# Layer-norm statistics of the attention prologue shared between VectorE and ScalarE, with the first projections moved one block earlier

A Trainium2 kernel in raw Bass, reviewed for correctness before it was run.

## The reference

~~~python
import numpy as np
import jax
import jax.numpy as jnp
def _softmax(x, axis=-1):
    return jax.nn.softmax(x, axis=axis)
def _gelu(x):
    return jax.nn.gelu(x, approximate=True)
def _silu(x):
    return jax.nn.silu(x)
def _sigmoid(x):
    return jax.nn.sigmoid(x)
def _layernorm(x, axis=-1, eps=1e-05):
    m = jnp.mean(x, axis=axis, keepdims=True)
    v = jnp.var(x, axis=axis, keepdims=True)
    return (x - m) / jnp.sqrt(v + eps)
def _scatter_add(tgt, idx, src, axis=0):
    return tgt.at[idx].add(src)
def _segment_sum(src, seg, n):
    return jax.ops.segment_sum(src, seg, n)
kernel_name = 'mk_recurrent_d1_jaxref_r4_53a5fc'
def setup_inputs(seed: int=0):
    np.random.seed(seed)
    _w = jnp.asarray
    def _L0_attn_setup():
        import jax, jax.numpy as jnp
        import numpy as np
        B, S, HID = (2, 512, 512)
        H, D, K = (16, 128, 4)
        ROPE_BASE = 1000000.0
        EPS_NORM = 1e-06
        def _silu(u):
            return u * jax.nn.sigmoid(u)
        def _causal_dwconv(x_bsc, w_ck):
            C, Kw = w_ck.shape
            y = jax.lax.conv_general_dilated(x_bsc.transpose(0, 2, 1), w_ck[:, None, :], (1,), [(Kw - 1, 0)], dimension_numbers=('NCH', 'OIH', 'NCH'), feature_group_count=C)
            return y.transpose(0, 2, 1)
        def _lag(u, s):
            if s == 0:
                return u
            pad = [(0, 0), (s, 0)] + [(0, 0)] * (u.ndim - 2)
            return jnp.pad(u, pad)[:, :u.shape[1]]
        key = jax.random.key(seed)
        ks = jax.random.split(key, 12)
        p = lambda k, shape: jax.random.normal(k, shape, jnp.float32) * 0.02
        x = jax.random.normal(ks[0], (B, S, HID), jnp.float32)
        return {'x': x, 'Wq': p(ks[1], (HID, H * D)), 'Wk': p(ks[2], (HID, H * D)), 'Wv': p(ks[3], (HID, H * D)), 'Wz': p(ks[4], (HID, H * D)), 'Wa': p(ks[5], (HID, H)), 'Wb': p(ks[6], (HID, H)), 'conv_q_w': p(ks[7], (H * D, K)), 'conv_k_w': p(ks[8], (H * D, K)), 'conv_v_w': p(ks[9], (H * D, K)), 'norm_w': jnp.ones((H * D,), jnp.float32), 'Wout': p(ks[10], (H * D, HID))}
    _L0_attn_in = _L0_attn_setup()
    def _L0_ffn_setup():
        import jax, jax.numpy as jnp
        import numpy as np
        @jax.custom_vjp
        def ste_sign(x):
            return jnp.sign(x)
        def _ste_fwd(x):
            return (jnp.sign(x), None)
        def _ste_bwd(_, g):
            return (g,)
        ste_sign.defvjp(_ste_fwd, _ste_bwd)
        D_MODEL = 512
        D_HIDDEN = 2048
        key = jax.random.key(seed)
        k_x, k_up, k_dn = jax.random.split(key, 3)
        x = jax.random.normal(k_x, (2, 512, D_MODEL), dtype=jnp.float32)
        up_weight = jax.random.normal(k_up, (D_HIDDEN, D_MODEL), dtype=jnp.float32) * 0.02
        down_weight = jax.random.normal(k_dn, (D_MODEL, D_HIDDEN), dtype=jnp.float32) * 0.02
        up_scale = jnp.ones((D_HIDDEN,), dtype=jnp.float32)
        down_scale = jnp.ones((D_MODEL,), dtype=jnp.float32)
        output_scale = jnp.ones((1,), dtype=jnp.float32)
        return {'x': x, 'up_weight': up_weight, 'down_weight': down_weight, 'up_scale': up_scale, 'down_scale': down_scale, 'output_scale': output_scale}
    _L0_ffn_in = _L0_ffn_setup()
    _d = {'L0_attn_x': _L0_attn_in['x'], 'L0_attn_Wq': _L0_attn_in['Wq'], 'L0_attn_Wk': _L0_attn_in['Wk'], 'L0_attn_Wv': _L0_attn_in['Wv'], 'L0_attn_Wz': _L0_attn_in['Wz'], 'L0_attn_Wa': _L0_attn_in['Wa'], 'L0_attn_Wb': _L0_attn_in['Wb'], 'L0_attn_conv_q_w': _L0_attn_in['conv_q_w'], 'L0_attn_conv_k_w': _L0_attn_in['conv_k_w'], 'L0_attn_conv_v_w': _L0_attn_in['conv_v_w'], 'L0_attn_norm_w': _L0_attn_in['norm_w'], 'L0_attn_Wout': _L0_attn_in['Wout'], 'L0_ffn_up_weight': _L0_ffn_in['up_weight'], 'L0_ffn_down_weight': _L0_ffn_in['down_weight'], 'L0_ffn_up_scale': _L0_ffn_in['up_scale'], 'L0_ffn_down_scale': _L0_ffn_in['down_scale'], 'L0_ffn_output_scale': _L0_ffn_in['output_scale']}
    _x0 = _d['L0_attn_x']
    _d['L0_attn_x'] = jax.random.normal(jax.random.fold_in(jax.random.key(seed), 1), (1, 2048, 512), dtype=_x0.dtype)
    del _x0
    return _d
def reference(L0_attn_x, L0_attn_Wq, L0_attn_Wk, L0_attn_Wv, L0_attn_Wz, L0_attn_Wa, L0_attn_Wb, L0_attn_conv_q_w, L0_attn_conv_k_w, L0_attn_conv_v_w, L0_attn_norm_w, L0_attn_Wout, L0_ffn_up_weight, L0_ffn_down_weight, L0_ffn_up_scale, L0_ffn_down_scale, L0_ffn_output_scale):
    def _L0_attn_ref(x, Wq, Wk, Wv, Wz, Wa, Wb, conv_q_w, conv_k_w, conv_v_w, norm_w, Wout):
        import jax, jax.numpy as jnp
        import numpy as np
        B, S, HID = (2, 512, 512)
        H, D, K = (16, 128, 4)
        ROPE_BASE = 1000000.0
        EPS_NORM = 1e-06
        def _silu(u):
            return u * jax.nn.sigmoid(u)
        def _causal_dwconv(x_bsc, w_ck):
            C, Kw = w_ck.shape
            y = jax.lax.conv_general_dilated(x_bsc.transpose(0, 2, 1), w_ck[:, None, :], (1,), [(Kw - 1, 0)], dimension_numbers=('NCH', 'OIH', 'NCH'), feature_group_count=C)
            return y.transpose(0, 2, 1)
        def _lag(u, s):
            if s == 0:
                return u
            pad = [(0, 0), (s, 0)] + [(0, 0)] * (u.ndim - 2)
            return jnp.pad(u, pad)[:, :u.shape[1]]
        Bc, Sc, _ = x.shape
        q = _silu(x @ Wq)
        k = _silu(x @ Wk)
        v = _silu(x @ Wv)
        z = x @ Wz
        a = x @ Wa
        b = x @ Wb
        q = _causal_dwconv(q, conv_q_w)
        k = _causal_dwconv(k, conv_k_w)
        v = _causal_dwconv(v, conv_v_w)
        q = q.reshape(Bc, Sc, H, D)
        k = k.reshape(Bc, Sc, H, D)
        v = v.reshape(Bc, Sc, H, D)
        inv = 1.0 / ROPE_BASE ** (jnp.arange(0, D, 2, dtype=jnp.float32) / D)
        fr = jnp.arange(Sc, dtype=jnp.float32)[:, None] * inv[None, :]
        cos = jnp.concatenate([jnp.cos(fr), jnp.cos(fr)], -1)[None, :, None, :]
        sin = jnp.concatenate([jnp.sin(fr), jnp.sin(fr)], -1)[None, :, None, :]
        def rot_half(u):
            u1, u2 = jnp.split(u, 2, axis=-1)
            return jnp.concatenate([-u2, u1], axis=-1)
        q = q * cos + rot_half(q) * sin
        k = k * cos + rot_half(k) * sin
        q = q / jnp.maximum(jnp.linalg.norm(q, axis=-1, keepdims=True), 1e-12)
        k = k / jnp.maximum(jnp.linalg.norm(k, axis=-1, keepdims=True), 1e-12)
        scale = 1.0 / D ** 0.5
        out = jnp.zeros_like(v)
        for s in range(K):
            k_s = _lag(k, s)
            v_s = _lag(v, s)
            a_s = _lag(a, s)
            attn = jnp.einsum('bshd,bshd->bsh', q, k_s) * scale
            gate = jax.nn.sigmoid(a_s * b)
            out = out + (attn * gate)[..., None] * v_s
        out = out.reshape(Bc, Sc, H * D)
        rms = jax.lax.rsqrt(jnp.mean(out * out, axis=-1, keepdims=True) + EPS_NORM)
        out = out * rms * norm_w * _silu(z)
        return out @ Wout
    def _L0_ffn_ref(x, up_weight, down_weight, up_scale, down_scale, output_scale):
        import jax, jax.numpy as jnp
        import numpy as np
        @jax.custom_vjp
        def ste_sign(x):
            return jnp.sign(x)
        def _ste_fwd(x):
            return (jnp.sign(x), None)
        def _ste_bwd(_, g):
            return (g,)
        ste_sign.defvjp(_ste_fwd, _ste_bwd)
        D_MODEL = 512
        D_HIDDEN = 2048
        up_w = ste_sign(up_weight)
        down_w = ste_sign(down_weight)
        hidden = jnp.einsum('bsd,hd->bsh', x, up_w) * up_scale
        hidden = jax.nn.relu(hidden)
        out = jnp.einsum('bsh,dh->bsd', hidden, down_w) * down_scale
        return out * output_scale
    x = L0_attn_x
    xn = _layernorm(x, axis=-1)
    s = _L0_attn_ref(xn, L0_attn_Wq, L0_attn_Wk, L0_attn_Wv, L0_attn_Wz, L0_attn_Wa, L0_attn_Wb, L0_attn_conv_q_w, L0_attn_conv_k_w, L0_attn_conv_v_w, L0_attn_norm_w, L0_attn_Wout)
    g = _silu(_L0_ffn_ref(xn, L0_ffn_up_weight, L0_ffn_down_weight, L0_ffn_up_scale, L0_ffn_down_scale, L0_ffn_output_scale))
    x = x + s * g
    return x
_drawn_inputs = setup_inputs
def setup_inputs(seed=0):
    import zlib
    import numpy as np
    out = dict(_drawn_inputs(seed))
    spreads = {'L0_attn_norm_w': (1.0, 0.2),
     'L0_ffn_up_scale': (1.0, 0.2),
     'L0_ffn_down_scale': (1.0, 0.2)}
    factors = {}
    for name, (base, spread) in spreads.items():
        noise = np.random.default_rng([zlib.crc32(name.encode()), seed]).standard_normal(out[name].shape)
        drawn = base * np.exp(spread * noise) if base else spread * noise
        out[name] = jnp.asarray(drawn.astype(out[name].dtype))
    for name, factor in factors.items():
        out[name] = (out[name] * factor).astype(out[name].dtype)
    return out
~~~

## The kernel before

This version passed the check below.

Parts that the change does not touch are left out, as marked.

~~~python
import concourse.bass as bass
from concourse import mybir
from contextlib import ExitStack
def gated_recurrent_block_kernel(
    nc: bass.Bass,
    x: bass.AP,
    wq: bass.AP,
    wk: bass.AP,
    wv: bass.AP,
    wz: bass.AP,
    wa: bass.AP,
    wb: bass.AP,
    conv_q: bass.AP,
    conv_k: bass.AP,
    conv_v: bass.AP,
    norm_w: bass.AP,
    wout: bass.AP,
    up_t: bass.AP,
    down_t: bass.AP,
    up_scale: bass.AP,
    down_scale: bass.AP,
    output_scale: bass.AP,
# ... lines 23 to 26 left out
):
    fp32 = mybir.dt.float32
    f32r = mybir.dt.float32r
    ALU = mybir.AluOpType
    ACT = mybir.ActivationFunctionType
    P = 128
    S, HID = x.shape
    KT = HID // P
    HD = wq.shape[1]
    D = P
    H = HD // D
    FH = up_t.shape[1]
    FT = FH // P
    CH = 512
    G = S // CH
    BC = CH // P
    NB = S // P
    LAGS = 4
    HALO = LAGS - 1
    TAPS = 4
    BW = P + LAGS
    AB = 2 * H
    LN_EPS, RMS_EPS, NORM_FLOOR = 1e-5, 1e-6, 1e-24
    SCALE = float(D) ** -0.5
    C_ID, C_SEL, C_HALO, C_BAND, C_PER = 0, P, 2 * P, 3 * P, 3 * P + BW
    o_scratch = nc.dram_tensor("o_scratch", [HD, S], fp32).ap()
# ... lines 53 to 57 left out
    with top:
        def sb(name, shape, dt=fp32, at=top):
            return at.enter_context(nc.sbuf_tensor(name, shape, dt))
        def sem(name, at=top):
            return at.enter_context(nc.semaphore(name))
# ... lines 63 to 72 left out
        WG = 2
        up_raw = sb("up_raw", [P, 2, KT, WG * P])
        down_raw = sb("down_raw", [P, 2, WG, HID])
        up_in = [sem(f"up_in{i}") for i in range(2)]
        down_in = [sem(f"down_in{i}") for i in range(2)]
# ... lines 78 to 84 left out
        SQ_EARLY = 2 * BC
# ... lines 86 to 95 left out
        banks = [top.enter_context(nc.psum_tensor(f"bank{i}", [P, 512], fp32)) for i in range(4)]
        pair = top.enter_context(nc.psum_tensor("bank45", [P, 1024], fp32))
        banks2 = [top.enter_context(nc.psum_tensor(f"bank{i}", [P, 512], fp32)) for i in (6, 7)]
# ... lines 99 to 113 left out
def attention(nc, env):
    (fp32, f32r, ALU, ACT, P, S, HID, KT, H, D, CH, G, BC, NB, LAGS, HALO, TAPS, BW, AB, SCALE, LN_EPS,
     NORM_FLOOR, sb, sem, wait) = (
        env[n] for n in ("fp32", "f32r", "ALU", "ACT", "P", "S", "HID", "KT", "H", "D", "CH", "G", "BC", "NB",
                         "LAGS", "HALO", "TAPS", "BW", "AB", "SCALE", "LN_EPS", "NORM_FLOOR", "sb", "sem",
                         "wait"))
    (const, neg_half, x_hi, x_lo, sq_sum, ident, sel_own, sel_next, band, period, banks, pair, banks2, cw, gate0,
# ... lines 121 to 127 left out
    NC = H * G
    HALF = D // 2
    with ExitStack() as ctx:
# ... lines 131 to 140 left out
        sel_r = sb("sel_r", [P, 2, P], f32r, at=ctx)
        gate_k = sb("gate_k", [P, G, BC, LAGS], at=ctx)
        gates = sb("gates", [P, BC, LAGS], at=ctx)
        coef = sb("coef", [P, 2, BC, BW], at=ctx)
        v_tok = sb("v_tok", [P, NB, D], at=ctx)
        z_act = sb("z_act", [P, 2, CH], at=ctx)
        out_sq = sb("out_sq", [P, CH], at=ctx)
        o_buf = sb("o_buf", [P, 2, CH], at=ctx)
        bank_qv, bank_kz = banks[0], banks[1]
        bank_tqv, bank_tk = banks[2], banks[3]
        bank_out, bank_rq = banks2
        scores = pair[:, :].rearrange("p (b n) -> p b n", b=BC)[:, :, 0:BW]
        def flat(t, dims):
            return t if dims == 2 else t.rearrange("p a b -> p (a b)" if dims == 3 else "p a b c -> p (a b c)")
        homes = (flat(up_raw[:, :, :, :], 4), flat(down_raw[:, :, :, :], 4), flat(v_tok[:, :, :], 3),
                 rot["k"][:, :])
        xt = [home.rearrange("p (b d) -> p b d", b=BC) for home in homes]
        spare = flat(coef[:, :, :, :], 4)
        stats = spare[:, 0:6 * NB].rearrange("p (b n) -> p b n", b=NB)
        mean_var = spare[:, 6 * NB:8 * NB].rearrange("p (b n) -> p b n", b=NB)
        rstd = spare[:, 8 * NB:9 * NB]
        ab_raw, ab_hi, ab_lo = raw["z"], w_hi["z"], w_lo["z"]
        ab_t = rot["q"][0:AB, 0:S]
        ab = out_sq[:, :].rearrange("p (b n) -> p b n", b=NB)
        bx = flat(v_tok[:, :, :], 3)[:, 0:(NB + 1) * H * LAGS].rearrange(
            "p (b h r) -> p b h r", b=NB + 1, h=H)
        turn_banks = (banks[2][:, :], banks[3][:, :], pair[:, 0:CH], pair[:, CH:2 * CH])
        ab_banks = (banks2[0][:, :], banks2[1][:, :])
        bank_ab, pick_banks = pair[:, 0:CH], (pair[:, CH:2 * CH], banks2[0][:, :])
        HALF_NB = NB // 2
        const_in = sem("const_in", ctx)
        x_in = [sem(f"x_in{i}", ctx) for i in range(BC + G - 1)]
        small_in = sem("small_in", ctx)
        ab_zeroed = sem("ab_zeroed", ctx)
        root_set = sem("root_set", ctx)
        ab_in = sem("ab_in", ctx)
        stats_done = sem("stats_done", ctx)
        moments = sem("moments", ctx)
        var_eps = sem("var_eps", ctx)
        rstd_done = sem("rstd_done", ctx)
        normed = sem("normed", ctx)
        turned_x = sem("turned_x", ctx)
        hi_done = sem("hi_done", ctx)
        lo_done = sem("lo_done", ctx)
        abw_hi = sem("abw_hi", ctx)
        abw_lo = sem("abw_lo", ctx)
        ab_proj = sem("ab_proj", ctx)
        abt_done = sem("abt_done", ctx)
        ab_turned = sem("ab_turned", ctx)
        ab_done = sem("ab_done", ctx)
        bx_done = sem("bx_done", ctx)
        picked = sem("picked", ctx)
        prod_done = sem("prod_done", ctx)
        tanh_done = sem("tanh_done", ctx)
        gate_done = sem("gate_done", ctx)
        tables_in = sem("tables_in", ctx)
        cleared = sem("cleared", ctx)
        proj_done = {n: sem(f"proj_done_{n}", ctx) for n in "qkvz"}
        silu_done = {n: sem(f"silu_done_{n}", ctx) for n in "qkv"}
        tap_done = {n: sem(f"tap_done_{n}", ctx) for n in "qkv"}
# ... lines 201 to 225 left out
        def back(h, g, k):
            h2, g2 = (h, g - k) if g >= k else (h - 1, g - k + G)
            if isinstance(h2, int) and not 0 <= h2 < H:
                return None
            return h2, g2
        def schedule(eng, step):
# ... lines 232 to 248 left out
        def _(sp):
            def load_x(g):
                sp.dma_start(xt[g], x_view[:, g * BC:(g + 1) * BC, :]).then_inc(x_in[BC + g - 1], 16)
            x_view = env["x"].rearrange("(b p) d -> p b d", p=P)
            for b in range(BC):
                sp.dma_start(xt[0][:, b, :], x_view[:, b, :]).then_inc(x_in[b], 16)
                if b == 0:
                    sp.dma_start(const[:, :], env["masks"]).then_inc(const_in, 16)
# ... lines 257 to 277 left out
            def step(h, g):
                c = h * G + g
                if not is_last(h):
                    if g == 0:
                        for n in "qkv":
                            load_weights(n, h + 1)
                    if g == 2:
                        load_weights("z", h + 1)
                if not (isinstance(h, int) and h >= H):
                    for n in "qk":
                        wait(sp, conv_done[n], 3 * c + 3)
                        wait(sp, rope_done[n], 3 * (c - 1))
                        for to, frm in ((0, HALF), (HALF, 0)):
                            sp.dma_start(swapped[n][to:to + HALF, g % 2, :], y[n][frm:frm + HALF, g % 2, :]
                                         ).then_inc(swap_in[n][g % 2], 16)
                if at := back(h, g, 3):
                    h3, g3 = at
                    wait(sp, o_done, c - 2)
                    sp.dma_start(o_scratch[bass.ds(h3 * D, D), cols(g3)], o_buf[:, g3 % 2, :]
                                 ).then_inc(o_stored[g3 % 2], 16)
            for i in range(2):
                env["load_ffn_weights"](sp, i)
            schedule(sp, step)
        @block.gpsimd
        def _(pool):
            def root_of_variance(b):
                pool.wait_ge(moments, b + 1)
                nc.gpsimd.tensor_scalar(rstd[:, b:b + 1], mean_var[:, b, 1:2], LN_EPS, None, ALU.add
                                        ).then_inc(var_eps, 1)
                pool.wait_ge(var_eps, b + 1)
                nc.gpsimd.tensor_tensor(rstd[:, b:b + 1], rstd[:, b:b + 1], neg_half[:, b:b + 1], ALU.pow
                                        ).then_inc(rstd_done, 1)
            nc.gpsimd.memset(neg_half[:, :], -0.5).then_inc(root_set, 1)
            nc.gpsimd.memset(ab_raw[:, :, :], 0.0).then_inc(ab_zeroed, 1)
            pool.wait_ge(root_set, 1)
            for b in range(BC):
                root_of_variance(b)
            nc.gpsimd.memset(ones[:, :], 1.0).then_inc(ones_set, 1)
            for n in "qkv":
                nc.gpsimd.memset(u[n][:, 0, 0:HALO], 0.0).then_inc(cleared, 1)
            nc.gpsimd.memset(rot["q"][:, S:S + LAGS], 0.0).then_inc(cleared, 1)
            nc.gpsimd.memset(rq_parts[:, NB, :, :].bitcast(fp32), 0.0).then_inc(cleared, 1)
            nc.gpsimd.memset(sq_sum[:, :], 0.0).then_inc(cleared, 1)
            def split_lo(n, h):
                wait(pool, whi_done[n], h + 1)
                nc.gpsimd.tensor_tensor(w_lo[n][:, :, :], raw[n][:, :, :], w_hi[n][:, :, :].bitcast(fp32),
                                        ALU.subtract).then_inc(wlo_done[n], 1)
            for b in range(BC, NB):
                root_of_variance(b)
                if b == 2 * BC - 1:
                    pool.wait_ge(abw_hi, 1)
                    nc.gpsimd.tensor_tensor(ab_lo[:, :, :], ab_raw[:, :, :], ab_hi[:, :, :].bitcast(fp32),
                                            ALU.subtract).then_inc(abw_lo, 1)
                if b in (BC + 1, 2 * BC + 1, 3 * BC + 1):
                    split_lo("qkv"[b // BC - 1], 0)
            split_lo("z", 0)
            pool.wait_ge(const_in, 16)
            pool.wait_ge(gate_done, 2)
            def step(h, g):
                c = h * G + g
                if at := back(h, g, 1):
                    h1, g1 = at
                    blocks = slice(g1 * BC, (g1 + 1) * BC)
                    wait(pool, floor_done, c)
                    nc.gpsimd.tensor_tensor(rnorm[:, g1 % 2, :], norms[:, g1 % 2, :],
                                            neg_half[:, 0:2 * BC], ALU.pow).then_inc(root_done, 1)
                    wait(pool, root_done, c)
                    wait(pool, rq_done, c - 1)
                    spread = (rnorm[:, g1 % 2, 0:BC][:, :, None].broadcast_to([P, BC, LAGS]),
                              period[:, None, :].broadcast_to([P, BC, LAGS]))
                    nc.gpsimd.tensor_tensor(rq_x[:, :, :], *spread, ALU.mult).then_inc(rq_spread, 1)
                    wait(pool, rq_picked, c - 3)
                    nc.gpsimd.tensor_tensor(rq_parts[:, blocks, 0, :], *spread, ALU.mult).then_inc(rq_spread, 1)
                    wait(pool, rq_spread, 2 * c)
                    nc.gpsimd.tensor_tensor(rq_parts[:, blocks, 1, :], rq_x[:, :, :],
                                            rq_parts[:, blocks, 0, :].bitcast(fp32), ALU.subtract
                                            ).then_inc(rq_done, 1)
                    wait(pool, gates_done, c - 3)
                    nc.gpsimd.tensor_tensor(
                        gate_k[:, g1, :, :], gate0[:, blocks, bass.ds(h1 * LAGS, LAGS)],
                        rnorm[:, g1 % 2, BC:2 * BC][:, :, None].broadcast_to([P, BC, LAGS]),
                        ALU.mult).then_inc(rnorm_done, 1)
                if g == 1 and back(h, g, 0) and not (isinstance(h, int) and h == 0):
                    split_lo("z", h)
                if g == 3 and not is_last(h):
                    for n in "qkv":
                        split_lo(n, h + 1)
            schedule(pool, step)
        @block.scalar
        def _(act):
            def ab_out(g):
                act.wait_ge(ab_proj, g + 1)
                nc.scalar.activation(ab_t[:, g * CH:(g + 1) * CH], ab_banks[g % 2][0:AB, :], ACT.Copy
                                     ).then_inc(abt_done, 1)
            act.wait_ge(const_in, 16)
            nc.scalar.activation(sel_r[:, :, :].rearrange("p a n -> p (a n)"), const[:, P:3 * P], ACT.Copy
                                 ).then_inc(sel_done, 1)
            for b in range(NB):
                if b == BC:
                    act.wait_ge(ab_in, 32)
                    nc.scalar.activation(ab_hi[:, :, :], ab_raw[:, :, :], ACT.Copy).then_inc(abw_hi, 1)
                act.wait_ge(turned_x, b + 1)
                nc.scalar.activation(x_hi[:, :, b * P:(b + 1) * P],
                                     turn_banks[b % 4].rearrange("p (t n) -> p t n", t=KT),
                                     ACT.Copy).then_inc(hi_done, 1)
                if b % 3 == 2 and b // 3 < 3:
                    n = "qkv"[b // 3]
                    act.wait_ge(raw_in[n], 16)
                    nc.scalar.activation(w_hi[n][:, :, :], raw[n][:, :, :], ACT.Copy).then_inc(whi_done[n], 1)
                if b == 3 * BC:
                    ab_out(0)
            ab_out(1)
            act.wait_ge(small_in, 16 * 5)
            act.wait_ge(cleared, 6)
            def split_hi(n, h, c):
                wait(act, raw_in[n], 16 * (h + 1))
                wait(act, proj_done[n], c + 1)
                nc.scalar.activation(w_hi[n][:, :, :], raw[n][:, :, :], ACT.Copy).then_inc(whi_done[n], 1)
            def silu_and_tap(n, bank, h, g, c):
                wait(act, proj_done[n], c + 1)
                wait(act, conv_done[n], 3 * (c - 1))
                nc.scalar.activation(u[n][:, g % 2, HALO:], bank[:, :], ACT.Silu).then_inc(silu_done[n], 1)
                wait(act, conv_done[n], 3 * c)
                wait(act, silu_done[n], 2 * c + 1)
                if n == "v":
                    wait(act, turned_v, c - 1)
                else:
                    wait(act, rope_done[n], 3 * (c - 1))
                    wait(act, turned_qk, c - 1)
                if g < G - 1:
                    nc.scalar.activation(u[n][:, (g + 1) % 2, 0:HALO], bank[:, CH - HALO:CH], ACT.Silu
                                         ).then_inc(silu_done[n], 1)
                else:
                    nc.scalar.activation(u[n][:, 0, 0:HALO], rot["q"][:, S:S + HALO], ACT.Copy
                                         ).then_inc(silu_done[n], 1)
                nc.scalar.activation(y[n][:, g % 2, :], u[n][:, g % 2, 0:CH], ACT.Copy,
                                     scale=cw[n][:, bass.ds(h * TAPS, 1)]).then_inc(tap_done[n], 1)
            silu_and_tap("q", bank_qv, 0, 0, 0)
# ... lines 416 to 418 left out
            act.wait_ge(raw_in["z"], 16)
            nc.scalar.activation(w_hi["z"][:, :, :], raw["z"][:, :, :], ACT.Copy).then_inc(whi_done["z"], 1)
            def step(h, g):
                c = h * G + g
                front = back(h, g, 0)
                if at := back(h, g, 1):
# ... lines 425 to 427 left out
                    for i, bank in enumerate((bank_tqv, bank_tk)):
                        for b in range(BC):
                            block_of = bank[:, b * P:(b + 1) * P]
                            last = nc.scalar.activation(block_of, block_of, ACT.Square,
                                                        accum_out=norms[:, g1 % 2, i * BC + b:i * BC + b + 1])
                    last.then_inc(norms_done, 1)
                if front and not is_start(h, g):
                    silu_and_tap("q", bank_qv, h, g, c)
                    silu_and_tap("k", bank_kz, h, g, c)
                if at := back(h, g, 1):
# ... lines 438 to 440 left out
                    nc.scalar.activation(v_tok[:, g1 * BC:(g1 + 1) * BC, :],
                                         bank_tqv[:, :].rearrange("p (b d) -> p b d", b=BC),
                                         ACT.Copy).then_inc(v_tok_done, 1)
                if g == 3 and not is_last(h):
                    split_hi("q", h + 1, c)
                if front:
                    silu_and_tap("v", bank_qv, h, g, c)
                if g == 3 and not is_last(h):
                    split_hi("k", h + 1, c)
                    split_hi("v", h + 1, c)
                if back(h, g, 3):
                    wait(act, out_done, c - 2)
                    wait(act, sq_added, c - 3)
                    nc.scalar.activation(out_sq[:, :], bank_out[:, :], ACT.Square).then_inc(out_sq_done, 1)
                if is_start(h, g - 1):
                    for i in range(2):
                        part = gate0[:, i * HALF_NB:(i + 1) * HALF_NB, :]
                        act.wait_ge(prod_done, i + 1)
                        nc.scalar.activation(part, part, ACT.Tanh, scale=0.5).then_inc(tanh_done, 1)
                if at := back(h, g, 2):
                    g2 = at[1]
                    wait(act, proj_done["z"], c - 1)
                    wait(act, o_done, c - 3)
                    nc.scalar.activation(z_act[:, g2 % 2, :], bank_kz[:, :], ACT.Silu).then_inc(z_done, 1)
                if g == 1 and front and not (isinstance(h, int) and h == 0):
                    split_hi("z", h, c - 2)
            schedule(act, step)
        @block.vector
        def _(dve):
            def moments_of(b):
                if b < BC:
                    dve.wait_ge(x_in[b], 16)
                elif b % BC == 0:
                    dve.wait_ge(x_in[BC - 1 + b // BC], 16)
                nc.vector.bn_stats(stats[:, b, :], xt[b // BC][:, b % BC, :]).then_inc(stats_done, 1)
                dve.wait_ge(stats_done, b + 1)
                nc.vector.bn_aggr(mean_var[:, b, :], stats[:, b, :]).then_inc(moments, 1)
            def normalize(b):
                part = xt[b // BC][:, b % BC, :]
                dve.wait_ge(rstd_done, b + 1)
                nc.vector.tensor_scalar(part, part, mean_var[:, b, 0:1], rstd[:, b:b + 1],
                                        ALU.subtract, ALU.mult).then_inc(normed, 1)
            def x_low(b):
                dve.wait_ge(hi_done, b + 1)
                nc.vector.tensor_tensor(
                    x_lo[:, :, b * P:(b + 1) * P], turn_banks[b % 4].rearrange("p (t n) -> p t n", t=KT),
                    x_hi[:, :, b * P:(b + 1) * P].bitcast(fp32), ALU.subtract).then_inc(lo_done, 1)
            for b in range(NB + 4):
                if b < NB:
                    moments_of(b)
                if 2 <= b < NB + 2:
                    normalize(b - 2)
                if b >= 4:
                    x_low(b - 4)
            def conv_tap(n, i, h, g, c):
                if i == 1:
                    wait(dve, tap_done[n], c + 1)
                else:
                    wait(dve, conv_done[n], 3 * c + i - 1)
                nc.vector.scalar_tensor_tensor(
                    y[n][:, g % 2, :], u[n][:, g % 2, i:i + CH], cw[n][:, bass.ds(h * TAPS + i, 1)],
                    y[n][:, g % 2, :], ALU.mult, ALU.add).then_inc(conv_done[n], 1)
            def rope(n, i, g, c):
                to, sw = rot[n][:, cols(g)], swapped[n][:, g % 2, :]
                if i == 0:
                    wait(dve, conv_done[n], 3 * c + 3)
                    wait(dve, scores_done, c - 3)
                    op = nc.vector.tensor_tensor(to, y[n][:, g % 2, :], cos[:, cols(g)], ALU.mult)
                elif i == 1:
                    wait(dve, swap_in[n][g % 2], 32 * (c // 2 + 1) if isinstance(c, int) else
                         c * 16 + (32 if g % 2 == 0 else 16))
                    op = nc.vector.tensor_tensor(sw, sw, sin[:, cols(g)], ALU.mult)
                else:
                    wait(dve, rope_done[n], 3 * c + 2)
                    op = nc.vector.tensor_tensor(to, to, sw, ALU.add)
                op.then_inc(rope_done[n], 1)
            def step(h, g):
                c = h * G + g
                if at := back(h, g, 1):
                    g1 = at[1]
                    wait(dve, norms_done, c)
                    nc.vector.tensor_scalar(norms[:, g1 % 2, :], norms[:, g1 % 2, :], NORM_FLOOR, None, ALU.max
                                            ).then_inc(floor_done, 1)
                if back(h, g, 0):
# ... lines 525 to 527 left out
                if is_start(h, g):
# ... lines 529 to 533 left out
                    for r in range(LAGS):
                        nc.vector.tensor_scalar(bx[:, 0:NB, :, r], ab[:, :, H:AB], period[:, r:r + 1], None, ALU.mult
                                                ).then_inc(bx_done, 1)
                if is_start(h, g - 1):
                    for i in range(2):
                        blocks = slice(i * HALF_NB, (i + 1) * HALF_NB)
                        dve.wait_ge(picked, i + 1)
                        nc.vector.tensor_tensor(
                            gate0[:, blocks, :].rearrange("p b (h r) -> p b h r", h=H),
                            pick_banks[i].rearrange("p (b h r) -> p b h r", b=HALF_NB, h=H),
                            ab[:, blocks, 0:H][:, :, :, None].broadcast_to([P, HALF_NB, H, LAGS]),
                            ALU.mult).then_inc(prod_done, 1)
                if is_start(h, g):
                    dve.wait_ge(tables_in, 32)
# ... lines 548 to 556 left out
                if is_start(h, g - 1):
                    for i in range(2):
                        part = gate0[:, i * HALF_NB:(i + 1) * HALF_NB, :]
                        dve.wait_ge(tanh_done, i + 1)
                        nc.vector.tensor_scalar(part, part, 1.0, 0.5 * SCALE, ALU.add, ALU.mult
                                                ).then_inc(gate_done, 1)
                at2, at3 = back(h, g, 2), back(h, g, 3)
                if at2:
# ... lines 565 to 568 left out
                    nc.vector.tensor_reduce(gates[:, :, :], parts.rearrange("p b k r -> p b r k"),
                                            mybir.AxisListType.X, ALU.add).then_inc(rq_joined, 1)
                    wait(dve, rq_joined, c - 1)
                    wait(dve, rnorm_done, c - 1)
                    nc.vector.tensor_tensor(gates[:, :, :], gates[:, :, :], gate_k[:, g2, :, :], ALU.mult
                                            ).then_inc(gates_done, 1)
                    wait(dve, scores_done, c - 1)
                    wait(dve, out_done, c - 2)
                    wait(dve, gates_done, c - 1)
                    nc.vector.tensor_tensor(
                        w.rearrange("p b (a r) -> p b a r", r=LAGS),
                        scores.rearrange("p b (a r) -> p b a r", r=LAGS),
                        gates[:, :, None, :].broadcast_to([P, BC, BW // LAGS, LAGS]),
                        ALU.mult).then_inc(gated, 1)
                if at3:
                    h3, g3 = at3
                    wait(dve, out_sq_done, c - 2)
                    wait(dve, z_done, c - 2)
                    wait(dve, o_stored[g3 % 2], 16 * ((c - 3) // 2) if isinstance(c, int) else
                         8 * (c - 3) - (8 if g3 % 2 else 0))
                    nc.vector.scalar_tensor_tensor(o_buf[:, g3 % 2, :], bank_out[:, :],
                                                   nw_sb[:, bass.ds(h3, 1)], z_act[:, g3 % 2, :],
                                                   ALU.mult, ALU.mult).then_inc(o_done, 1)
                if at2:
                    wait(dve, gated, c - 1)
                    nc.vector.tensor_tensor(w, w, band[:, None, :].broadcast_to([P, BC, BW]), ALU.mult
                                            ).then_inc(coef_done, 1)
                if at3:
                    nc.vector.tensor_tensor(sq_sum[:, cols(g3)], sq_sum[:, cols(g3)], out_sq[:, :], ALU.add
                                            ).then_inc(sq_added, 1)
            schedule(dve, step)
        @block.tensor
        def _(pe):
            def turn_x(b):
                pe.wait_ge(normed, b + 1)
                wait(pe, lo_done, b - 3)
                for t in range(KT):
                    last = nc.tensor.transpose(turn_banks[b % 4][:, t * P:(t + 1) * P],
                                               xt[b // BC][:, b % BC, t * P:(t + 1) * P], ident)
                last.then_inc(turned_x, 1)
            TERMS = 3 * KT
            def project_ab(g, terms=range(TERMS)):
                if terms[0] == 0:
                    pe.wait_ge(abw_lo, 1)
                    pe.wait_ge(lo_done, (g + 1) * BC)
                    wait(pe, abt_done, g - 1)
                for i in terms:
                    w, part = ((ab_hi, x_hi), (ab_lo, x_hi), (ab_hi, x_lo))[i // KT]
                    last = nc.tensor.matmul(ab_banks[g % 2], w[:, i % KT, :], part[:, i % KT, cols(g)],
                                            start=(i == 0), stop=(i == TERMS - 1))
                if terms[-1] == TERMS - 1:
                    last.then_inc(ab_proj, 1)
            def project(n, bank, h, g, c, terms=range(TERMS)):
                if terms[0] == 0:
                    wait(pe, wlo_done[n], h + 1)
                for i in terms:
                    w, part = ((w_hi, x_hi), (w_lo, x_hi), (w_hi, x_lo))[i // KT]
                    last = nc.tensor.matmul(bank[:, :], w[n][:, i % KT, :], part[:, i % KT, cols(g)],
                                            start=(i == 0), stop=(i == TERMS - 1))
                if terms[-1] == TERMS - 1:
                    last.then_inc(proj_done[n], 1)
            pe.wait_ge(const_in, 16)
            for b in range(NB):
                turn_x(b)
                half = range(b % 2 * TERMS // 2, (b % 2 + 1) * TERMS // 2)
                if b // 2 == BC:
                    pe.wait_ge(lo_done, BC)
                    project("q", bank_qv, 0, 0, 0, half)
                elif b // 2 == BC + 1:
                    project_ab(0, half)
                elif b // 2 == BC + 2:
                    project("k", bank_kz, 0, 0, 0, half)
                elif b // 2 == BC + 3:
                    project_ab(1, half)
            project_ab(2)
            project_ab(3)
            pe.wait_ge(cleared, 6)
            def turn_v(g1, c):
                wait(pe, norms_done, c)
                wait(pe, conv_done["v"], 3 * c)
                for b in range(BC):
                    last = nc.tensor.transpose(bank_tqv[:, b * P:(b + 1) * P],
                                               y["v"][:, g1 % 2, b * P:(b + 1) * P], ident)
                last.then_inc(turned_v, 1)
            def sum_values(g3, c):
                wait(pe, coef_done, c - 2)
                wait(pe, v_tok_done, c - 2)
                wait(pe, o_done, c - 3)
                if g3 > 0:
                    nc.tensor.matmul(bank_out[:, 0:LAGS], v_tok[:, g3 * BC - 1, :],
                                     coef[:, (g3 - 1) % 2, BC - 1, P:BW], start=True, stop=False,
                                     skip_group_check=True)
                for b in range(BC):
                    width = BW if b < BC - 1 else P
                    last = nc.tensor.matmul(bank_out[:, b * P:b * P + width], v_tok[:, g3 * BC + b, :],
                                            coef[:, g3 % 2, b, 0:width], start=(b == 0 and g3 == 0),
                                            stop=(b == BC - 1), skip_group_check=True)
                last.then_inc(out_done, 1)
            def step(h, g):
# ... lines 668 to 670 left out
                if at1:
# ... lines 672 to 679 left out
                    last.then_inc(turned_qk, 1)
                if front and not is_start(h, g):
                    wait(pe, silu_done["v"], 2 * c)
                    project("q", bank_qv, h, g, c)
                if is_start(h, g - 1):
                    pe.wait_ge(bx_done, LAGS + 1)
                    for i in range(2):
# ... lines 687 to 690 left out
                        nc.tensor.matmul(pick_banks[i], sel_next, after, start=False, stop=True
                                         ).then_inc(picked, 1)
                if front and not is_start(h, g):
                    wait(pe, z_done, c - 2)
                    project("k", bank_kz, h, g, c)
# ... lines 696 to 708 left out
                if at2:
                    if front:
                        wait(pe, silu_done["k"], 2 * c + 2)
                    else:
                        wait(pe, z_done, c - 2)
                    project("z", bank_kz, at2[0], at2[1], c - 2)
                if at1 and not front:
                    turn_v(at1[1], c)
                if at3 and not front:
                    if not at2:
                        pe.wait_ge(ones_set, 1)
                        pe.wait_ge(sq_added, NC - BC + SQ_EARLY // BC)
                        sum_squares(bank_tk, range(SQ_EARLY))
                    sum_values(at3[1], c)
                if at2:
                    g2 = at2[1]
                    ahead = 1 if g2 < G - 1 else 0
                    wait(pe, rq_done, c - 1 + ahead)
                    wait(pe, gates_done, c - 2)
# ... lines 728 to 743 left out
def ffn_and_output(nc, env):
    (fp32, f32r, ALU, ACT, P, S, HID, KT, H, D, HD, FT, CH, G, BC, NB, RMS_EPS, sb, sem, wait) = (
        env[n] for n in ("fp32", "f32r", "ALU", "ACT", "P", "S", "HID", "KT", "H", "D", "HD", "FT", "CH", "G",
                         "BC", "NB", "RMS_EPS", "sb", "sem", "wait"))
# ... lines 748 to 752 left out
    g_scratch = nc.dram_tensor("g_scratch", [S, HID], fp32).ap().rearrange("(b p) d -> p b d", p=P)
    x_view = env["x"].rearrange("(b p) d -> p b d", p=P)
    out_view = env["out"].rearrange("(b p) d -> p b d", p=P)
    WR = 4
    with ExitStack() as ctx:
# ... lines 758 to 871 left out
        @block.gpsimd
        def _(pool):
            pool.wait_ge(mean_done, 1)
            nc.gpsimd.tensor_tensor(rms[:, :], mean_sq[:, :], neg_half[:, 0:NB], ALU.pow).then_inc(rms_done, 1)
        @block.scalar
        def _(act):
# ... lines 878 to 885 left out
            def wout_hi(a, t):
                nc.scalar.activation(wo_tile(x_hi, a, t), wo_raw[:, t, :], ACT.Copy).then_inc(wo_hi_done, 1)
            def hidden(n, j, wout=None):
                i = n * FT + j
                if wout is not None:
# ... lines 891 to 896 left out
                wait(act, down_done, i - 1)
                nc.scalar.activation(hid_hi[:, j % 2, :], relu[:, j % 2, :], ACT.Copy).then_inc(hid_hi_done, 1)
                if wout is not None:
                    wout_hi(n - 1, wout)
# ... lines 901 to 904 left out
            def out_chunk(n):
                for h in range(H):
# ... lines 907 to 913 left out
                    else:
                        wait(act, proj_used, n * H + h - 1)
                    nc.scalar.activation(o_hi[:, h % 2, :], o_raw[:, h % WR, :], ACT.Copy).then_inc(o_hi_done, 1)
                    if is_first(n) and 1 <= h <= BC:
                        silu_g(G - 1, [h - 1])
# ... lines 919 to 934 left out
        def _(dve):
# ... lines 936 to 953 left out
            def finish(n, b, sums, last=False):
# ... lines 955 to 962 left out
                nc.vector.scalar_tensor_tensor(
                    y_out[:, b, :], sums[b], rms[:, bass.ds(n * BC + b, 1)], g_res[:, b, :],
                    ALU.mult, ALU.mult).then_inc(acc_read, 1)
                wait(dve, acc_read, (G + n) * BC + b + 1)
                nc.vector.tensor_tensor(y_out[:, b, :], y_out[:, b, :], x_res[:, b, :], ALU.add
# ... lines 968 to 990 left out
            nc.vector.tensor_scalar(
                mean_sq[:, :], bank_sq[:, 0:2 * NB].rearrange("p (b r) -> p b r", r=2)[:, :, 0],
                1.0 / HD, RMS_EPS, ALU.mult, ALU.add).then_inc(mean_done, 1)
            dve.wait_ge(scaled, 1)
            for j in range(FT):
# ... lines 996 to 1092 left out
def kernel(**inputs):
# ... lines 1094 to 1119 left out
    for name, a in arrays.items():
        a = np.ascontiguousarray(a)
        feed[f"in_{name}"] = a
        args[name] = nc.dram_tensor(f"in_{name}", a.shape, mybir.dt.from_np(a.dtype), kind="ExternalInput").ap()
    args["out"] = nc.dram_tensor("out_y", (seq, hid), mybir.dt.float32, kind="ExternalOutput").ap()
# ... lines 1125 to 1128 left out
~~~

## The change

The prologue normalises sixteen blocks of x, and VectorE carried all the statistics. The change gives blocks 5, 7, 9, 11, 13 and 15 to ScalarE. A Copy with an accumulator sums x, GpSimd turns the sum into minus the mean, and a Square with that bias and an accumulator sums the squared deviations. GpSimd then forms rstd as before, and VectorE adds the negated mean instead of subtracting it. TensorE starts its interleaved q, ab and k projections one block sooner.

~~~diff
--- before.py
+++ after.py
@@ -158,8 +158,11 @@
         spare = flat(coef[:, :, :, :], 4)
         stats = spare[:, 0:6 * NB].rearrange("p (b n) -> p b n", b=NB)
         mean_var = spare[:, 6 * NB:8 * NB].rearrange("p (b n) -> p b n", b=NB)
         rstd = spare[:, 8 * NB:9 * NB]
+        AHEAD = BC + 1
+        by_act = [b for b in range(NB) if b >= AHEAD and (b - AHEAD) % 2 == 0]
+        unused = y["v"]
         ab_raw, ab_hi, ab_lo = raw["z"], w_hi["z"], w_lo["z"]
         ab_t = rot["q"][0:AB, 0:S]
         ab = out_sq[:, :].rearrange("p (b n) -> p b n", b=NB)
         bx = flat(v_tok[:, :, :], 3)[:, 0:(NB + 1) * H * LAGS].rearrange(
@@ -175,8 +178,11 @@
         root_set = sem("root_set", ctx)
         ab_in = sem("ab_in", ctx)
         stats_done = sem("stats_done", ctx)
         moments = sem("moments", ctx)
+        x_summed = sem("x_summed", ctx)
+        minus_mean = sem("minus_mean", ctx)
+        squares_summed = sem("squares_summed", ctx)
         var_eps = sem("var_eps", ctx)
         rstd_done = sem("rstd_done", ctx)
         normed = sem("normed", ctx)
         turned_x = sem("turned_x", ctx)
@@ -300,18 +306,30 @@
             schedule(sp, step)
         @block.gpsimd
         def _(pool):
             def root_of_variance(b):
-                pool.wait_ge(moments, b + 1)
-                nc.gpsimd.tensor_scalar(rstd[:, b:b + 1], mean_var[:, b, 1:2], LN_EPS, None, ALU.add
-                                        ).then_inc(var_eps, 1)
+                before = len([i for i in by_act if i < b])
+                if b in by_act:
+                    pool.wait_ge(squares_summed, before + 1)
+                    nc.gpsimd.tensor_scalar(rstd[:, b:b + 1], mean_var[:, b, 1:2], 1.0 / HID, LN_EPS,
+                                            ALU.mult, ALU.add).then_inc(var_eps, 1)
+                else:
+                    pool.wait_ge(moments, b + 1 - before)
+                    nc.gpsimd.tensor_scalar(rstd[:, b:b + 1], mean_var[:, b, 1:2], LN_EPS, None, ALU.add
+                                            ).then_inc(var_eps, 1)
                 pool.wait_ge(var_eps, b + 1)
                 nc.gpsimd.tensor_tensor(rstd[:, b:b + 1], rstd[:, b:b + 1], neg_half[:, b:b + 1], ALU.pow
                                         ).then_inc(rstd_done, 1)
+            def mean_from_sum(i):
+                mean = mean_var[:, by_act[i], 0:1]
+                pool.wait_ge(x_summed, i + 1)
+                nc.gpsimd.tensor_scalar(mean, mean, -1.0 / HID, None, ALU.mult).then_inc(minus_mean, 1)
             nc.gpsimd.memset(neg_half[:, :], -0.5).then_inc(root_set, 1)
             nc.gpsimd.memset(ab_raw[:, :, :], 0.0).then_inc(ab_zeroed, 1)
             pool.wait_ge(root_set, 1)
             for b in range(BC):
+                if b == BC - 1:
+                    mean_from_sum(0)
                 root_of_variance(b)
             nc.gpsimd.memset(ones[:, :], 1.0).then_inc(ones_set, 1)
             for n in "qkv":
                 nc.gpsimd.memset(u[n][:, 0, 0:HALO], 0.0).then_inc(cleared, 1)
@@ -322,8 +340,10 @@
                 wait(pool, whi_done[n], h + 1)
                 nc.gpsimd.tensor_tensor(w_lo[n][:, :, :], raw[n][:, :, :], w_hi[n][:, :, :].bitcast(fp32),
                                         ALU.subtract).then_inc(wlo_done[n], 1)
             for b in range(BC, NB):
+                if b + 2 in by_act and b > BC:
+                    mean_from_sum(by_act.index(b + 2))
                 root_of_variance(b)
                 if b == 2 * BC - 1:
                     pool.wait_ge(abw_hi, 1)
                     nc.gpsimd.tensor_tensor(ab_lo[:, :, :], ab_raw[:, :, :], ab_hi[:, :, :].bitcast(fp32),
@@ -371,16 +391,36 @@
                                      ).then_inc(abt_done, 1)
             act.wait_ge(const_in, 16)
             nc.scalar.activation(sel_r[:, :, :].rearrange("p a n -> p (a n)"), const[:, P:3 * P], ACT.Copy
                                  ).then_inc(sel_done, 1)
+            def sum_x(i):
+                b = by_act[i]
+                if i > 0:
+                    act.wait_ge(x_summed, i)
+                act.wait_ge(x_in[BC - 1 + b // BC], 16)
+                nc.scalar.activation(unused[:, 0, :], xt[b // BC][:, b % BC, :], ACT.Copy,
+                                     accum_out=mean_var[:, b, 0:1]).then_inc(x_summed, 1)
+            def sum_squares_of_x(i):
+                b = by_act[i]
+                if i > 0:
+                    act.wait_ge(squares_summed, i)
+                act.wait_ge(minus_mean, i + 1)
+                nc.scalar.activation(unused[:, 1, :], xt[b // BC][:, b % BC, :], ACT.Square,
+                                     bias=mean_var[:, b, 0:1], accum_out=mean_var[:, b, 1:2]
+                                     ).then_inc(squares_summed, 1)
             for b in range(NB):
+                stats_next = b + AHEAD in by_act
+                if stats_next:
+                    sum_x(by_act.index(b + AHEAD))
                 if b == BC:
                     act.wait_ge(ab_in, 32)
                     nc.scalar.activation(ab_hi[:, :, :], ab_raw[:, :, :], ACT.Copy).then_inc(abw_hi, 1)
                 act.wait_ge(turned_x, b + 1)
                 nc.scalar.activation(x_hi[:, :, b * P:(b + 1) * P],
                                      turn_banks[b % 4].rearrange("p (t n) -> p t n", t=KT),
                                      ACT.Copy).then_inc(hi_done, 1)
+                if stats_next:
+                    sum_squares_of_x(by_act.index(b + AHEAD))
                 if b % 3 == 2 and b // 3 < 3:
                     n = "qkv"[b // 3]
                     act.wait_ge(raw_in[n], 16)
                     nc.scalar.activation(w_hi[n][:, :, :], raw[n][:, :, :], ACT.Copy).then_inc(whi_done[n], 1)
@@ -467,27 +507,29 @@
             schedule(act, step)
         @block.vector
         def _(dve):
             def moments_of(b):
+                i = b - len([a for a in by_act if a < b])
                 if b < BC:
                     dve.wait_ge(x_in[b], 16)
                 elif b % BC == 0:
                     dve.wait_ge(x_in[BC - 1 + b // BC], 16)
                 nc.vector.bn_stats(stats[:, b, :], xt[b // BC][:, b % BC, :]).then_inc(stats_done, 1)
-                dve.wait_ge(stats_done, b + 1)
+                dve.wait_ge(stats_done, i + 1)
                 nc.vector.bn_aggr(mean_var[:, b, :], stats[:, b, :]).then_inc(moments, 1)
             def normalize(b):
                 part = xt[b // BC][:, b % BC, :]
                 dve.wait_ge(rstd_done, b + 1)
                 nc.vector.tensor_scalar(part, part, mean_var[:, b, 0:1], rstd[:, b:b + 1],
-                                        ALU.subtract, ALU.mult).then_inc(normed, 1)
+                                        ALU.add if b in by_act else ALU.subtract, ALU.mult
+                                        ).then_inc(normed, 1)
             def x_low(b):
                 dve.wait_ge(hi_done, b + 1)
                 nc.vector.tensor_tensor(
                     x_lo[:, :, b * P:(b + 1) * P], turn_banks[b % 4].rearrange("p (t n) -> p t n", t=KT),
                     x_hi[:, :, b * P:(b + 1) * P].bitcast(fp32), ALU.subtract).then_inc(lo_done, 1)
             for b in range(NB + 4):
-                if b < NB:
+                if b < NB and b not in by_act:
                     moments_of(b)
                 if 2 <= b < NB + 2:
                     normalize(b - 2)
                 if b >= 4:
@@ -629,17 +671,18 @@
                     last.then_inc(proj_done[n], 1)
             pe.wait_ge(const_in, 16)
             for b in range(NB):
                 turn_x(b)
-                half = range(b % 2 * TERMS // 2, (b % 2 + 1) * TERMS // 2)
-                if b // 2 == BC:
+                half = range((b + 1) % 2 * TERMS // 2, ((b + 1) % 2 + 1) * TERMS // 2)
+                at = (b + 1) // 2
+                if at == BC:
                     pe.wait_ge(lo_done, BC)
                     project("q", bank_qv, 0, 0, 0, half)
-                elif b // 2 == BC + 1:
+                elif at == BC + 1:
                     project_ab(0, half)
-                elif b // 2 == BC + 2:
+                elif at == BC + 2:
                     project("k", bank_kz, 0, 0, 0, half)
-                elif b // 2 == BC + 3:
+                elif at == BC + 3:
                     project_ab(1, half)
             project_ab(2)
             project_ab(3)
             pe.wait_ge(cleared, 6)
~~~

## The check

The check is the build for the chip, then a run in the instruction-level simulator with its race detector on. The run must end, and the outputs must be finite and agree with the reference within bounds. The ways it can end:

A. it passes
B. a data race: two accesses to the same memory (SBUF, PSUM or DRAM) that nothing orders, a PSUM bank conflict among them
C. a semaphore race: a wait that different increments can meet, or an increment or clear that is not ordered with a wait and can change what the wait sees
D. deadlock or hang: instructions wait on each other for ever, whether the build finds the cycle, the simulator stops, or the run times out
E. NaN or inf turns up in an output or on the way
F. wrong values: finite, but they differ from the reference by more than the check allows
G. a read of memory that was never written or still holds another tile's data, or an access out of bounds
H. the build refuses the kernel: no space, an operand or instruction that the hardware rules do not allow, or a check of the builder such as low-precision accumulation
I. the chip stops the program with an error

## The review, before the run

Numbers: NB=16, BC=4, AHEAD=5, so `by_act` = [5,7,9,11,13,15], index i = 0..5.

**Counts.** `x_summed`, `minus_mean` and `squares_summed` each reach 6, and each has a single incrementing engine. ScalarE calls `sum_x(i)` at loop trips b=0,2,4,6,8,10. GpSimd calls `mean_from_sum` at b=3 in the first loop and at b=5,7,9,11,13 in the second, indices 0..5 in order. `b > BC` excludes nothing that is needed.

VectorE does moments for 0,1,2,3,4,6,8,10,12,14. `pool.wait_ge(moments, b + 1 - before)` gives 5 for block 4, 6 for block 6 and 7 for block 8, each the matching ordinal. `dve.wait_ge(stats_done, i + 1)` gives 7 for block 8, which is also right. `var_eps` and `rstd_done` still rise once per block.

**Deadlock.** ScalarE at b=2j stops in `sum_squares_of_x(j)` until GpSimd reaches b=2j+3.
- GpSimd must first finish root 2j+1. For j≥2 that is a ScalarE block whose squares were issued at ScalarE trip 2j-4. For j=0 and 1 it is an ordinary VectorE block.
- GpSimd must also finish root 2j+2, whose moments come first in VectorE step 2j+2.
- VectorE reaches that step after `x_low(2j-3)` and `normalize(2j-1)`, which need only earlier ScalarE trips.
- GpSimd's `split_lo` at b=5, 9, 13 needs `whi_done` from ScalarE trips 2, 5, 8. Trip 2 needs `minus_mean` 2, which GpSimd issues at b=5 before the split.
- `abw_hi`, awaited at GpSimd b=7, is produced in ScalarE trip 4 before that trip's squares.

No cycle was found.

**x in place.** ScalarE reads raw `xt` for block b, and VectorE overwrites it in `normalize(b)`. The order is `squares_summed` → root → `rstd_done` → normalize. The DMA is covered by `act.wait_ge(x_in[BC - 1 + b // BC], 16)`: semaphore 4 for blocks 5 and 7, 5 for 9 and 11, 6 for 13 and 15. VectorE's own group waits sit at blocks 4, 8 and 12, none of which is skipped.

**mean_var.** The sum is read by GpSimd after `x_summed`, and the bias by ScalarE after `minus_mean`. VectorE's read of the negated mean is ordered through `minus_mean` → `squares_summed` → `rstd_done`. The later reuse of `coef` by VectorE follows `rstd_done` 16.

**Dump area `y["v"]`.** Slots 0 and 1 are [P,512], equal to HID. Repeated writes are ordered by `act.wait_ge(x_summed, i)` and `act.wait_ge(squares_summed, i)`. The first real tap into slot 0 follows the wait on `minus_mean` 6, which implies `x_summed` 6. Slot 1's last dump precedes `rstd_done` 16, `normed` 16 and `turned_x` 16, which ScalarE awaits. The swap DMAs read only q and k.

**TensorE.** For b=7,8 `at` is 4 and `half` is 0..5 then 6..11. The pairs 9,10 / 11,12 / 13,14 follow the same way, and b=15 does nothing.
- `turn_x(7)` already waits `lo_done` 4, so group 0 of x is ready.
- `turn_x(13)` waits `lo_done` 10, above the 8 that `project_ab(1)` needs.
- wlo q, abw_lo and wlo k come from GpSimd b=5, 7 and 9, none of which depends on the TensorE trips that await them.
- Open groups use `banks[0]`, `banks[1]` and `banks2`; the transposes use `banks[2]`, `banks[3]` and `pair`, so no first-matmul flag clears another group.
- `ab_out(0)` at ScalarE b=12 follows a group finished at b=10.

**Numerics.** sum(x)·(-1/512) is the negated mean, and the squares of x plus that bias sum to 512·var. `1.0 / HID, LN_EPS, ALU.mult, ALU.add` gives var+eps. The sign matches `ALU.add if b in by_act`. The accumulator must overwrite its target rather than add to it; the passing kernel already relies on that, because `norms` is reused without clearing.

**Operands.** The Trainium skill's "ScalarE: Activation LUTs" gives func(scale·in+bias), with bias allowed as a [128,1] operand. Its activation-tables page says the accumulator works the same whichever table is read, which supports Copy and Square alike. Three more semaphores are a small addition against the 256 on the core, of which some are reserved.

**Least trust.** The hidden lines deserve the least: an absolute wait on `moments` or `stats_done` at 16 would now hang, since both end at 10, and an alias of `y["v"]` would race. Nothing shown suggests either. Copy with `accum_out` is also new here.

Chances: A 90, B 3, C 1, D 2, E 0.5, F 1.5, G 0.5, H 1, I 0.5.

Forecast: A

## The result

The version passed the check.

## An earlier try

An earlier version of this change deadlocked:

~~~text
DeadlockException: Deadlock detected!
simulate(): machine quiescent with 33 timeline(s) still parked — deadlock:
  core 0 I-1611: parked on SemWait { wait: SyncWait { sync_type: semaphore, id: 140, ant_name: Some("hi_done"), wait_mode: sem_ge_imm, wait_value: Some(4), wait_reg: None }, receive_overhead_ns: 7 }
  core 0 I-1613: parked on DeviceAcquire { device: Engine { engine: DVE, component: WAIT_STAGE }, role: OTHER, parts: DeviceParts { mask: 65535, mode: 0 } }
  core 0 I-1615: parked on DeviceAcquire { device: Engine { engine: DVE, component: WAIT_STAGE }, role: OTHER, parts: DeviceParts { mask: 65535, mode: 0 } }
  core 0 I-1617: parked on DeviceAcquire { device: Engine { engine: DVE, component: WAIT_STAGE }, role: OTHER, parts: DeviceParts { mask: 65535, mode: 0 } }
  core 0 I-1619: parked on DeviceAcquire { device: Engine { engine: DVE, component: WAIT_STAGE }, role: OTHER, parts: DeviceParts { mask: 65535, mode: 0 } }
  core 0 I-1621: parked on DeviceAcquire { device: Engine { engine: DVE, component: WAIT_STAGE }, role: OTHER, parts: DeviceParts { mask: 65535, mode: 0 } }
[cut]
~~~

From that version to this one:

~~~diff
--- before.py
+++ after.py
@@ -321,32 +321,34 @@
                                         ).then_inc(rstd_done, 1)
             def mean_from_sum(i):
                 mean = mean_var[:, by_act[i], 0:1]
                 pool.wait_ge(x_summed, i + 1)
                 nc.gpsimd.tensor_scalar(mean, mean, -1.0 / HID, None, ALU.mult).then_inc(minus_mean, 1)
             nc.gpsimd.memset(neg_half[:, :], -0.5).then_inc(root_set, 1)
             nc.gpsimd.memset(ab_raw[:, :, :], 0.0).then_inc(ab_zeroed, 1)
             pool.wait_ge(root_set, 1)
             for b in range(BC):
+                if b == BC - 1:
+                    mean_from_sum(0)
                 root_of_variance(b)
             nc.gpsimd.memset(ones[:, :], 1.0).then_inc(ones_set, 1)
             for n in "qkv":
                 nc.gpsimd.memset(u[n][:, 0, 0:HALO], 0.0).then_inc(cleared, 1)
             nc.gpsimd.memset(rot["q"][:, S:S + LAGS], 0.0).then_inc(cleared, 1)
             nc.gpsimd.memset(rq_parts[:, NB, :, :].bitcast(fp32), 0.0).then_inc(cleared, 1)
             nc.gpsimd.memset(sq_sum[:, :], 0.0).then_inc(cleared, 1)
             def split_lo(n, h):
                 wait(pool, whi_done[n], h + 1)
                 nc.gpsimd.tensor_tensor(w_lo[n][:, :, :], raw[n][:, :, :], w_hi[n][:, :, :].bitcast(fp32),
                                         ALU.subtract).then_inc(wlo_done[n], 1)
             for b in range(BC, NB):
-                if b - BC < len(by_act) * 2 and b % 2 == 0:
-                    mean_from_sum((b - BC) // 2)
+                if b + 2 in by_act and b > BC:
+                    mean_from_sum(by_act.index(b + 2))
                 root_of_variance(b)
                 if b == 2 * BC - 1:
                     pool.wait_ge(abw_hi, 1)
                     nc.gpsimd.tensor_tensor(ab_lo[:, :, :], ab_raw[:, :, :], ab_hi[:, :, :].bitcast(fp32),
                                             ALU.subtract).then_inc(abw_lo, 1)
                 if b in (BC + 1, 2 * BC + 1, 3 * BC + 1):
                     split_lo("qkv"[b // BC - 1], 0)
             split_lo("z", 0)
             pool.wait_ge(const_in, 16)
~~~

## Which parts matter

Each of these was run through the same check:

- the change without its part at lines 375 to 383 (from `for b in range(NB):`) of the kernel before: deadlocked ("DeadlockException: Deadlock detected! / simulate(): machine quiescent with 49 timeline(s) still parked — deadlock: /   core 0 I-1564: parked on SemWait { wait: SyncWait { sync_type: semaphore, id: 137, ant_name: Some("rstd_done"), wait_mode: sem_ge_imm, wait_value: Some(4), wait_reg: None }, receive_overhead_ns: 7 }")

## Why

With `by_act` = [5, 7, 9, 11, 13, 15], VectorE, ScalarE and GpSimd share the statistics in the prologue. The risk is a cycle between their program orders, and the earlier try shows where it was.

**The earlier deadlock.** GpSimd called `mean_from_sum(0)` in trip 4 and `mean_from_sum(1)` in trip 6.
- Code order on ScalarE, trip 2: `sum_x(1)`, the third `hi_done`, `sum_squares_of_x(1)`, then `whi_done["q"]`.
- Code order on GpSimd: trip 5 runs `root_of_variance(5)` and then `split_lo("q", 0)`. Only afterwards does trip 6 call `mean_from_sum(1)`.
- ScalarE waited in trip 2 for `minus_mean` 2, which stood behind GpSimd's split. The split waited for `whi_done["q"]` 1, which stood behind ScalarE's wait.
- `hi_done` therefore stopped at 3. VectorE parked in step 7, where `x_low(3)` waits for 4. That is the printed `hi_done`, `wait_value: Some(4)`.

**What removes it.** `if b + 2 in by_act and b > BC:` puts index 1 in GpSimd trip 5, ahead of both the root and the split. It needs `x_summed` 2, which ScalarE issues at the top of trip 2, before its own wait. ScalarE then passes the squares and raises `whi_done["q"]`.

The later splits hold too. The one in trip 9 needs ScalarE trip 5, which lies past the wait on `minus_mean` 3 (GpSimd trip 7). The one in trip 13 needs ScalarE trip 8, which lies past `minus_mean` 5 (GpSimd trip 11). By code order these two already held in the earlier version, which issued those means in trips 8 and 12. Moving index 0 to trip 3 does not look needed to break the cycle (not run on its own).

**The run without the ScalarE part.** GpSimd's `mean_from_sum(0)` stands before `root_of_variance(3)` and waits for `x_summed` 1, which nothing raises any more. `rstd_done` stops at 3. VectorE's `normalize(3)`, in step 5, waits for 4, as printed. This is a missing producer, not a cycle.

**Counts.** VectorE now raises `stats_done` and `moments` ten times. `dve.wait_ge(stats_done, i + 1)` and `pool.wait_ge(moments, b + 1 - before)` use the ordinal: block 6 waits for 6, block 12 for 9. With `b + 1` left in place, block 6 would wait for 7 while only six had been raised (not run).

**Memory.** ScalarE reads raw `xt` before VectorE overwrites it, through `squares_summed`, `rstd_done` and then `dve.wait_ge(rstd_done, b + 1)`. The dump rows of `y["v"]` are rewritten under `act.wait_ge(x_summed, i)` and `act.wait_ge(squares_summed, i)`. The `x_summed` wait is also implied: ScalarE has by then passed the wait on `minus_mean` of the previous index, which GpSimd raises after `x_summed`.

**Numbers.** The stored mean is negated, which suits the `Square` bias and matches `ALU.add if b in by_act else ALU.subtract`. GpSimd's `1.0 / HID, LN_EPS` turns the sum of squares into variance plus epsilon. Each accumulator cell of `mean_var` is used once. Keeping the subtraction for these blocks would shift them by twice the mean, scaled by rstd (not run).

**TensorE.** The projection halves now start at trip 7. `turn_x(7)` needs `rstd_done` 8, which GpSimd raises two trips after the q split. `turn_x(9)` and `turn_x(11)` likewise follow the splits of trips 7 and 9, so the earlier start adds no new wait that could close a cycle.

**Not settled.** No run isolates the count corrections, the sign, the dump waits or the TensorE shift. The left-out lines were not traced.

## On a chip

The sums now rest on ScalarE's accumulator output with Copy and Square. The Trainium skill's page "ScalarE activation tables: per-element evaluation and per-set limits" reports bitwise agreement with the accumulator for the functions tested but does not list them, so those two sums are not shown on a chip here. Whether the change saves time on a chip is shown by nothing above.

## The review in hindsight

The forecast was right. The deciding step was "Trip 2 needs `minus_mean` 2, which GpSimd issues at b=5 before the split." That is exactly the order the earlier try had reversed, and it was worked out from code order before this version was run. The bound before it, that ScalarE waits in trip 2j until GpSimd reaches trip 2j+3, is also correct.

One thing is thinner than it should be. The review names the splits in GpSimd trips 5, 9 and 13 and the ScalarE trips 2, 5 and 8 they need, but writes out only the first before "No cycle was found." The other two form no cycle either, through `minus_mean` 3 in GpSimd trip 7 and `minus_mean` 5 in trip 11.

It also gave the least trust to the hidden lines. The earlier try shows that the order inside GpSimd trip 5 was the more delicate place: there every `mean_from_sum` came one trip later, and by code order the delay of `mean_from_sum(1)` alone is enough to stop the machine.

## What to carry to other kernels

When work moves to another engine and that engine then waits in the middle of its loop, list what it still has to produce after the wait. Check that the engine it waits for does not need any of those products first, directly or through another engine. Write the two program orders side by side for every such meeting, since an instruction one trip later closed the cycle here. In a reported deadlock, use the parked semaphore's wait value to find how far each loop got, then look for the engines behind it.
